# Half-precision adjacency path with its own cast buffer, and a separate exponential buffer with reordered normalisation, in a raw-Bass graph-attention + residual layer-norm kernel

A Trainium2 kernel in raw Bass, reviewed for correctness before it was run.

## The reference

~~~python
import numpy as np
import jax
import jax.numpy as jnp
def _softmax(x, axis=-1):
    return jax.nn.softmax(x, axis=axis)
def _gelu(x):
    return jax.nn.gelu(x, approximate=True)
def _silu(x):
    return jax.nn.silu(x)
def _sigmoid(x):
    return jax.nn.sigmoid(x)
def _layernorm(x, axis=-1, eps=1e-5):
    m = jnp.mean(x, axis=axis, keepdims=True)
    v = jnp.var(x, axis=axis, keepdims=True)
    return (x - m) / jnp.sqrt(v + eps)
def _scatter_add(tgt, idx, src, axis=0):
    return tgt.at[idx].add(src)
def _segment_sum(src, seg, n):
    return jax.ops.segment_sum(src, seg, n)
kernel_name = 'mk_adj_resnorm_d1_adj_1024_8e1f95'
def setup_inputs(seed: int = 0):
    np.random.seed(seed)
    _w = jnp.asarray
    def _rec_inputs():
        import jax
        import jax.numpy as jnp
        _gk = jax.random.key(seed)
        x = -0.0002928 + 1 * jax.random.normal(jax.random.fold_in(_gk, 1), (16, 1024, 1024), jnp.float32)
        _a = jax.random.bernoulli(jax.random.fold_in(_gk, 2), 0.03125, (16, 1024, 1024))
        _a = jnp.logical_or(_a, jnp.swapaxes(_a, -1, -2))
        _a = jnp.logical_or(_a, jnp.eye(1024, dtype=bool))
        adj = _a.astype(jnp.int32)
        return x, adj
    x, adj = _rec_inputs()
    def _L0_gnn_setup():
        import jax, jax.numpy as jnp
        import numpy as np
        NEG_INF = -9000000000000000.0
        ALPHA = 0.2
        H, F = (16, 64)
        key = jax.random.key(seed)
        k1, k2, k3, k4, k5 = jax.random.split(key, 5)
        B, N, D = (8, 512, 1024)
        h = jax.random.normal(k1, (B, N, D), dtype=jnp.float32)
        adj = jax.random.randint(k2, (B, N, N), 0, 2, dtype=jnp.int32)
        adj_weight = jax.random.uniform(k3, (B, N, N), dtype=jnp.float32)
        W = jax.random.normal(k4, (1, D, D), dtype=jnp.float32) * (1.414 * (6.0 / (2 * D)) ** 0.5)
        a = jax.random.normal(k5, (1, H, 2 * F, 1), dtype=jnp.float32) * 0.1
        return {'h': h, 'adj': adj, 'adj_weight': adj_weight, 'W': W, 'a': a}
    _L0_gnn_all = _L0_gnn_setup()
    _L0_gnn_in = {k: v for k, v in _L0_gnn_all.items() if k in ('W', 'a', )}
    del _L0_gnn_all
    return {
        "x": x,
        "adj": adj,
        "L0_gnn_W": _L0_gnn_in["W"],
        "L0_gnn_a": _L0_gnn_in["a"],
    }
def reference(x, adj, L0_gnn_W, L0_gnn_a):
    import jax
    import jax.numpy as jnp
    def _L0_gnn_ref(h, adj, adj_weight, W, a):
        import jax, jax.numpy as jnp
        import numpy as np
        NEG_INF = -9000000000000000.0
        ALPHA = 0.2
        H, F = (16, 64)
        B, N, D = h.shape
        Wh = jnp.matmul(h, W)
        Wh = Wh.reshape(B, N, H, F).transpose(0, 2, 1, 3)
        Wh1 = jnp.matmul(Wh, a[:, :, :F, :])
        Wh2 = jnp.matmul(Wh, a[:, :, F:, :])
        e = jax.nn.leaky_relu(Wh1 + Wh2, negative_slope=ALPHA)
        mask = (adj == 0)[:, None, :, :]
        att = jnp.where(mask, NEG_INF, e)
        att = jax.nn.softmax(att, axis=-1)
        att = att * adj_weight[:, None, :, :]
        h_prime = jnp.matmul(att, Wh)
        h_prime = h_prime.transpose(0, 2, 1, 3).reshape(B, N, H * F)
        return jax.nn.elu(h_prime)
    x = _layernorm(x + _L0_gnn_ref(x, adj, adj, L0_gnn_W, L0_gnn_a), axis=-1)
    return x
_drawn_inputs = setup_inputs
def setup_inputs(seed=0):
    import zlib
    import numpy as np
    out = dict(_drawn_inputs(seed))
    spreads = {}
    factors = {}
    for name, (base, spread) in spreads.items():
        noise = np.random.default_rng([zlib.crc32(name.encode()), seed]).standard_normal(out[name].shape)
        drawn = base * np.exp(spread * noise) if base else spread * noise
        out[name] = jnp.asarray(drawn.astype(out[name].dtype))
    for name, factor in factors.items():
        out[name] = (out[name] * factor).astype(out[name].dtype)
    return out
~~~

## The kernel before

This version passed the check below.

~~~python
from contextlib import ExitStack
import concourse.bass as bass
from concourse import mybir
F32 = mybir.dt.float32
F32R = mybir.dt.float32r
BF16 = mybir.dt.bfloat16
I32 = mybir.dt.int32
ALU = mybir.AluOpType
ACT = mybir.ActivationFunctionType
AX_X = mybir.AxisListType.X
P = 128
NEG_INF = -9000000000000000.0
LOWEST = -3.0e38
ALPHA = 0.2
EPS = 1e-5
def gat_resnorm_kernel(nc: bass.Bass, x: bass.AP, adj: bass.AP, w: bass.AP, a: bass.AP, out: bass.AP):
    B, N, D = x.shape
    H = a.shape[1]
    F = D // H
    TILES = N // P
    CHUNKS = D // P
    HALF = 512
    HALVES = D // HALF
    HH = H // HALVES
    BANKS = 4
    UNITS = 2 * TILES * HALVES
    SECOND = TILES * HALVES
    assert N == D and UNITS % BANKS == 0 and TILES == 8 and HALVES == 2
    with ExitStack() as ctx:
        def sb(name, shape, dt):
            return ctx.enter_context(nc.sbuf_tensor(name, shape, dt))
        def ps(name, shape, dt):
            return ctx.enter_context(nc.psum_tensor(name, shape, dt))
        def sem(name):
            return ctx.enter_context(nc.semaphore(name))
        w_hi = sb("w_hi", [P, CHUNKS, D], F32R)
        w_lo = sb("w_lo", [P, CHUNKS, D], F32R)
        wh_hi = sb("wh_hi", [P, TILES, D], F32R)
        wh_lo = sb("wh_lo", [P, TILES, D], F32R)
        adj_t = sb("adj_t", [P, TILES, N], F32R)
        xt_hi = sb("xt_hi", [P, 2, D], F32R)
        xt_lo = sb("xt_lo", [P, 2, D], F32R)
        x_in = sb("x_in", [P, 2, D], F32)
        adj_in = sb("adj_in", [P, N], F32)
        work = sb("work", [P, 3, D], F32)
        h_new = work[:, 0, :]
        rows = work[:, 1:3, :]
        a_sum = sb("a_sum", [P, D], F32)
        scrap = sb("scrap", [P, D], BF16)
        count_scrap = sb("count_scrap", [P, N], BF16)
        ident = sb("ident", [P, P], F32)
        score = sb("score", [P, TILES, H], F32)
        count = sb("count", [P, TILES], F32)
        absent = sb("absent", [P, TILES], F32)
        any_edge = sb("any_edge", [P, TILES], F32)
        all_edges = sb("all_edges", [P, TILES], F32)
        top = sb("top", [P, TILES, H], F32)
        below = sb("below", [P, 2, TILES, H], F32)
        weight = sb("weight", [P, 2, TILES, H], F32)
        total = sb("total", [P, TILES, H], F32)
        scale = sb("scale", [P, TILES, H], F32)
        row_sum = sb("row_sum", [P, 2], F32)
        neg_mean = sb("neg_mean", [P, 2], F32)
        sq_sum = sb("sq_sum", [P, 2], F32)
        variance = sb("variance", [P, 2], F32)
        rstd = sb("rstd", [P, 2], F32)
        shift = sb("shift", [P, 2], F32)
        per_feature = sb("per_feature", [P, 1], F32)
        eps = sb("eps", [P, 1], F32)
        minus_half = sb("minus_half", [P, 1], F32)
        acc = ps("acc", [P, BANKS, HALF], F32)
        xt_ps = ps("xt_ps", [P, CHUNKS, P], F32)
        adj_ps = ps("adj_ps", [P, TILES, P], F32)
        w_loaded = [sem(f"w_loaded{s}") for s in range(3)]
        w_split = sem("w_split")
        a_loaded = sem("a_loaded")
        a_summed = sem("a_summed")
        w_rounded = sem("w_rounded")
        zeroed = sem("zeroed")
        consts_ready = sem("consts_ready")
        x_loaded = [sem(f"x_loaded{s}") for s in range(2)]
        x_turned = sem("x_turned")
        xt_rounded = sem("xt_rounded")
        xt_split = sem("xt_split")
        adj_loaded = sem("adj_loaded")
        adj_cast = sem("adj_cast")
        adj_turned = sem("adj_turned")
        adj_t_ready = sem("adj_t_ready")
        adj_counted = sem("adj_counted")
        product_done = sem("product_done")
        bank_free = sem("bank_free")
        wh_rounded = sem("wh_rounded")
        wh_split = sem("wh_split")
        scored = sem("scored")
        exp_ready = sem("exp_ready")
        x_used = sem("x_used")
        relu_added = sem("relu_added")
        row_summed = sem("row_summed")
        mean_ready = sem("mean_ready")
        squares_ready = sem("squares_ready")
        below_ready = sem("below_ready")
        weight_ready = sem("weight_ready")
        dve_step = sem("dve_step")
        pool_step = sem("pool_step")
        act_step = sem("act_step")
        rstd_ready = sem("rstd_ready")
        normed = sem("normed")
        stored = [sem(f"stored{s}") for s in range(2)]
        x_rows = x.rearrange("b n d -> (b n) d")
        adj_rows = adj.rearrange("b n d -> (b n) d")
        out_rows = out.rearrange("b n d -> (b n) d")
        w_rows = w.rearrange("o k n -> (o k) n")
        a_row = a.rearrange("o h f l -> (o l) (h f)")
        block = ctx.enter_context(nc.Block())
        @block.sync
        def _(sp):
            def load_x(b, t, slot):
                sp.dma_start(x_in[:, slot, :], x_rows[bass.ds(b * N + t * P, P), :]).then_inc(x_loaded[slot], 16)
            def load_adj(b, t):
                sp.dma_start(adj_in[:, :].bitcast(I32), adj_rows[bass.ds(b * N + t * P, P), :])\
                  .then_inc(adj_loaded, 16)
            def load_w(c):
                sp.dma_start(work[:, c % 3, :], w_rows[c * P:(c + 1) * P, :]).then_inc(w_loaded[c % 3], 16)
            load_x(0, 0, 0)
            load_adj(0, 0)
            sp.dma_start(work[:, 1:3, :].rearrange("p t d -> p (t d)"),
                         a_row.to_broadcast([P, 2 * D])).then_inc(a_loaded, 16)
            load_w(0)
            sp.wait_ge(a_summed, 1)
            load_w(1)
            load_w(2)
            for c in range(3, CHUNKS):
                sp.wait_ge(w_split, c - 2)
                load_w(c)
            def graph(b, last):
                for t in range(TILES - 1):
                    if t != 1:
                        sp.wait_ge(x_turned, 8 * b + max(t, 1))
                    load_x(b, t + 1, t % 2)
                    sp.wait_ge(adj_turned, 8 * b + t + 1)
                    sp.wait_ge(adj_counted, 8 * b + t + 1)
                    load_adj(b, t + 1)
                if not last:
                    sp.wait_ge(adj_turned, 8 * b + TILES)
                    sp.wait_ge(adj_counted, 8 * b + TILES)
                    load_adj(b + 1, 0)
                for i in range(TILES - 1):
                    if i < 2:
                        sp.wait_ge(x_turned, 8 * b + TILES - 1 + i)
                    else:
                        sp.wait_ge(x_used, 8 * b + i - 1)
                    load_x(b, i, (i + 1) % 2)
                if not last:
                    sp.wait_ge(x_used, 8 * b + TILES - 2)
                    load_x(b + 1, 0, 0)
                sp.wait_ge(x_used, 8 * b + TILES - 1)
                load_x(b, TILES - 1, 1)
            with sp.Fori(0, B - 1) as b:
                graph(b, False)
            graph(B - 1, True)
        @block.tensor
        def _(pe):
            def turn_x(g, slot, loads, first=False):
                pe.wait_ge(x_loaded[slot], 16 * loads)
                if not first:
                    pe.wait_ge(xt_split, g)
                for c in range(CHUNKS):
                    last = nc.tensor.transpose(xt_ps[:, c, :], x_in[:, slot, c * P:(c + 1) * P], ident[:, :])
                last.then_inc(x_turned, 1)
            def turn_adj(b, t):
                pe.wait_ge(adj_cast, 8 * b + t + 1)
                if t:
                    pe.wait_ge(adj_t_ready, 8 * b + t)
                for j in range(TILES):
                    last = nc.tensor.transpose(adj_ps[:, j, :], adj_in[:, j * P:(j + 1) * P], ident[:, :])
                last.then_inc(adj_turned, 1)
            def make_wh(b, t, h):
                if True:
                    u = t * HALVES + h
                    cols = slice(h * HALF, (h + 1) * HALF)
                    pe.wait_ge(bank_free, UNITS * b + u + 1)
                    pe.wait_ge(xt_split, 8 * b + t + 1)
                    for c in range(CHUNKS):
                        if u == 0:
                            pe.wait_ge(w_split, c + 1)
                        hi = xt_hi[:, t % 2, c * P:(c + 1) * P]
                        lo = xt_lo[:, t % 2, c * P:(c + 1) * P]
                        bank = acc[:, u % BANKS, :]
                        nc.tensor.matmul(bank, lo, w_hi[:, c, cols], start=(c == 0), stop=False)
                        nc.tensor.matmul(bank, hi, w_lo[:, c, cols], start=False, stop=False)
                        last = nc.tensor.matmul(bank, hi, w_hi[:, c, cols], start=False, stop=(c == CHUNKS - 1))
                    last.then_inc(product_done, 1)
            def gather(b, i):
                pe.wait_ge(adj_t_ready, 8 * b + i + 1)
                for h in range(HALVES):
                    u = SECOND + i * HALVES + h
                    cols = slice(h * HALF, (h + 1) * HALF)
                    pe.wait_ge(bank_free, UNITS * b + u + 1)
                    for j in range(TILES):
                        if i == 0:
                            pe.wait_ge(wh_split, SECOND * b + j * HALVES + h + 1)
                        edges = adj_t[:, i, j * P:(j + 1) * P]
                        bank = acc[:, u % BANKS, :]
                        nc.tensor.matmul(bank, edges, wh_lo[:, j, cols], start=(j == 0), stop=False)
                        last = nc.tensor.matmul(bank, edges, wh_hi[:, j, cols], start=False, stop=(j == TILES - 1))
                    last.then_inc(product_done, 1)
            def graph(b, last):
                for t in range(TILES):
                    make_wh(b, t, 0)
                    if t < TILES - 1:
                        turn_x(8 * b + t + 1, t % 2, 8 * b + t // 2 + (2 if t % 2 == 0 else 1))
                    turn_adj(b, t)
                    make_wh(b, t, 1)
                for i in range(TILES):
                    if i == TILES - 1 and not last:
                        turn_x(8 * b + TILES, 0, 8 * b + 9)
                    gather(b, i)
            pe.wait_ge(consts_ready, 1)
            turn_x(0, 0, 1, first=True)
            with pe.Fori(0, B - 1) as b:
                graph(b, False)
            graph(B - 1, True)
        @block.scalar
        def _(act):
            def cast_adj(g):
                act.wait_ge(adj_loaded, 16 * (g + 1))
                nc.scalar.activation(adj_in[:, :], adj_in[:, :].bitcast(I32), ACT.Copy).then_inc(adj_cast, 1)
            def round_xt(g, slot):
                act.wait_ge(x_turned, g + 1)
                nc.scalar.activation(xt_hi[:, slot, :], xt_ps[:, :, :].rearrange("p c q -> p (c q)"), ACT.Copy)\
                    .then_inc(xt_rounded, 1)
            def round_wh(b, t, h):
                u = t * HALVES + h
                act.wait_ge(product_done, UNITS * b + u + 1)
                nc.scalar.activation(wh_hi[:, t, h * HALF:(h + 1) * HALF], acc[:, u % BANKS, :], ACT.Copy)\
                    .then_inc(wh_rounded, 1)
            def norm_squares(b, i):
                act.wait_ge(mean_ready, 8 * b + i + 1)
                nc.scalar.activation(scrap[:, :], rows[:, i % 2, :], ACT.Square, bias=neg_mean[:, i % 2:i % 2 + 1],
                                     accum_out=sq_sum[:, i % 2:i % 2 + 1]).then_inc(squares_ready, 1)
            def norm_store(b, i):
                s = i % 2
                act.wait_ge(rstd_ready, 8 * b + i + 1)
                nc.scalar.activation(rows[:, s, :], rows[:, s, :], ACT.Identity, bias=shift[:, s:s + 1],
                                     scale=rstd[:, s:s + 1]).then_inc(normed, 1)
                act.wait_ge(normed, 8 * b + i + 1)
                act.dma_start(out_rows[bass.ds(b * N + i * P, P), :], rows[:, s, :]).then_inc(stored[s], 16)
            def exp_neg_part(b, i, h):
                s = i % 2
                k = 16 * b + 2 * i + h
                part = rows[:, s, h * HALF:(h + 1) * HALF]
                act.wait_ge(bank_free, UNITS * b + SECOND + 2 * i + h + 1 + BANKS)
                nc.scalar.activation(part, h_new[:, h * HALF:(h + 1) * HALF], ACT.Relu, scale=-1.0)\
                    .then_inc(act_step, 1)
                act.wait_ge(act_step, k + 1)
                nc.scalar.activation(part, part, ACT.Exp, scale=-1.0).then_inc(exp_ready, 1)
            def graph(b, last):
                for t in range(TILES):
                    round_wh(b, t, 0)
                    if t < TILES - 1:
                        round_xt(8 * b + t + 1, (t + 1) % 2)
                    act.wait_ge(adj_turned, 8 * b + t + 1)
                    nc.scalar.activation(adj_t[:, t, :], adj_ps[:, :, :].rearrange("p j q -> p (j q)"), ACT.Copy)\
                        .then_inc(adj_t_ready, 1)
                    if t < TILES - 1 or not last:
                        cast_adj(8 * b + t + 1)
                    round_wh(b, t, 1)
                act.wait_ge(below_ready, b + 1)
                nc.scalar.activation(weight[:, :, :, :], below[:, :, :, :], ACT.Exp).then_inc(weight_ready, 1)
                for i in range(TILES):
                    if i == TILES - 1 and not last:
                        round_xt(8 * b + TILES, 0)
                    act.wait_ge(stored[i % 2], 64 * b + 16 * (i // 2) + 16)
                    exp_neg_part(b, i, 0)
                    if i:
                        norm_squares(b, i - 1)
                    exp_neg_part(b, i, 1)
                    if i:
                        norm_store(b, i - 1)
                norm_squares(b, TILES - 1)
                norm_store(b, TILES - 1)
            cast_adj(0)
            round_xt(0, 0)
            for c in range(CHUNKS):
                act.wait_ge(w_loaded[c % 3], 16 * (c // 3 + 1))
                nc.scalar.activation(w_hi[:, c, :], work[:, c % 3, :], ACT.Copy).then_inc(w_rounded, 1)
            act.wait_ge(w_split, CHUNKS)
            with act.Fori(0, B - 1) as b:
                graph(b, False)
            graph(B - 1, True)
            for s in range(2):
                act.wait_ge(stored[s], 16 * (B * TILES // 2 + 1))
        @block.vector
        def _(dve):
            def split_xt(g, slot):
                dve.wait_ge(xt_rounded, g + 1)
                nc.vector.tensor_tensor(xt_lo[:, slot, :], xt_ps[:, :, :].rearrange("p c q -> p (c q)"),
                                        xt_hi[:, slot, :].bitcast(F32), ALU.subtract).then_inc(xt_split, 1)
            def count_edges(b, t):
                dve.wait_ge(adj_cast, 8 * b + t + 1)
                if t:
                    dve.wait_ge(adj_counted, 8 * b + t)
                nc.vector.tensor_scalar(count_scrap[:, :], adj_in[:, :], 0.0, None, ALU.not_equal, ALU.add,
                                        accum_out=count[:, t:t + 1]).then_inc(adj_counted, 1)
            def split_wh(b, t, h):
                u = t * HALVES + h
                cols = slice(h * HALF, (h + 1) * HALF)
                bank = acc[:, u % BANKS, :]
                dve.wait_ge(wh_rounded, SECOND * b + u + 1)
                nc.vector.tensor_tensor(wh_lo[:, t, cols], bank, wh_hi[:, t, cols].bitcast(F32), ALU.subtract)\
                    .then_inc(wh_split, 1)
                nc.vector.tensor_tensor(h_new[:, cols], bank, a_sum[:, cols], ALU.mult).then_inc(bank_free, 1)
            def score_wh(b, t, h):
                u = t * HALVES + h
                dve.wait_ge(bank_free, UNITS * b + u + 1 + BANKS)
                nc.vector.tensor_reduce(score[:, t, h * HH:(h + 1) * HH],
                                        h_new[:, h * HALF:(h + 1) * HALF].rearrange("p (h f) -> p h f", f=F),
                                        AX_X, ALU.add).then_inc(scored, 1)
            STEPS = 16
            def row_factors(b):
                done = [0]
                def step(ins):
                    done[0] += 1
                    ins.then_inc(dve_step, 1)
                    dve.wait_ge(dve_step, STEPS * b + done[0])
                def per_head(v):
                    return v[:, :].unsqueeze(2).to_broadcast([P, TILES, H])
                e_part, n_part = below[:, 0, :, :], below[:, 1, :, :]
                p, q = weight[:, 0, :, :], weight[:, 1, :, :]
                dve.wait_ge(scored, SECOND * (b + 1))
                dve.wait_ge(adj_counted, 8 * (b + 1))
                step(nc.vector.scalar_tensor_tensor(out=score[:, :, :], in0=score[:, :, :], scalar=ALPHA,
                                                    in1=score[:, :, :], op0=ALU.mult, op1=ALU.max))
                step(nc.vector.tensor_scalar(any_edge[:, :], count[:, :], 0.0, None, ALU.is_gt))
                step(nc.vector.tensor_scalar(all_edges[:, :], count[:, :], float(N), None, ALU.is_ge))
                step(nc.vector.tensor_scalar(absent[:, :], count[:, :], -1.0, float(N), ALU.mult, ALU.add))
                step(nc.vector.tensor_tensor(score[:, :, :], score[:, :, :], per_head(any_edge), ALU.mult))
                step(nc.vector.tensor_scalar(any_edge[:, :], any_edge[:, :], -NEG_INF, NEG_INF, ALU.mult, ALU.add))
                step(nc.vector.tensor_tensor(score[:, :, :], score[:, :, :], per_head(any_edge), ALU.add))
                step(nc.vector.tensor_scalar(all_edges[:, :], all_edges[:, :], LOWEST, NEG_INF, ALU.mult, ALU.add))
                step(nc.vector.tensor_tensor(top[:, :, :], score[:, :, :], per_head(all_edges), ALU.max))
                step(nc.vector.tensor_tensor(e_part, score[:, :, :], top[:, :, :], ALU.subtract))
                step(nc.vector.tensor_scalar(n_part, top[:, :, :], -1.0, NEG_INF, ALU.mult, ALU.add))
                nc.vector.tensor_scalar(n_part, n_part, 0.0, None, ALU.min).then_inc(below_ready, 1)
                dve.wait_ge(weight_ready, b + 1)
                step(nc.vector.tensor_tensor(total[:, :, :], p, per_head(count), ALU.mult))
                step(nc.vector.tensor_tensor(q, q, per_head(absent), ALU.mult))
                step(nc.vector.tensor_tensor(total[:, :, :], total[:, :, :], q, ALU.add))
                step(nc.vector.reciprocal(total[:, :, :], total[:, :, :]))
                nc.vector.tensor_tensor(scale[:, :, :], p, total[:, :, :], ALU.mult).then_inc(dve_step, 1)
                dve.wait_ge(dve_step, STEPS * b + done[0] + 1)
                assert done[0] + 1 == STEPS
            nc.vector.memset(per_feature[:, :], 1.0 / D).then_inc(stored[0], 16)
            nc.vector.memset(eps[:, :], EPS).then_inc(stored[1], 16)
            nc.vector.memset(minus_half[:, :], -0.5).then_inc(bank_free, BANKS)
            dve.wait_ge(a_loaded, 16)
            pair = work[:, 1:3, :].rearrange("p t (h s f) -> p (t h) s f", s=2, f=F)
            nc.vector.tensor_tensor(a_sum[:, :].rearrange("p (h f) -> p h f", f=F), pair[:, :, 0, :],
                                    pair[:, :, 1, :], ALU.add).then_inc(a_summed, 1)
            split_xt(0, 0)
            for c in range(CHUNKS):
                dve.wait_ge(w_rounded, c + 1)
                nc.vector.tensor_tensor(w_lo[:, c, :], work[:, c % 3, :], w_hi[:, c, :].bitcast(F32),
                                        ALU.subtract).then_inc(w_split, 1)
            dve.wait_ge(w_split, CHUNKS)
            def graph(b, last):
                for t in range(TILES):
                    split_wh(b, t, 0)
                    score_wh(b, t, 0)
                    if t < TILES - 1:
                        split_xt(8 * b + t + 1, (t + 1) % 2)
                    count_edges(b, t)
                    split_wh(b, t, 1)
                    score_wh(b, t, 1)
                row_factors(b)
                for i in range(TILES):
                    s = i % 2
                    if i == TILES - 1 and not last:
                        split_xt(8 * b + TILES, 0)
                    for h in range(HALVES):
                        u = SECOND + i * HALVES + h
                        dve.wait_ge(product_done, UNITS * b + u + 1)
                        nc.vector.tensor_tensor(
                            h_new[:, h * HALF:(h + 1) * HALF].rearrange("p (h f) -> p h f", f=F),
                            acc[:, u % BANKS, :].rearrange("p (h f) -> p h f", f=F),
                            scale[:, i, h * HH:(h + 1) * HH].unsqueeze(2).to_broadcast([P, HH, F]),
                            ALU.mult).then_inc(bank_free, 1)
                    n = TILES - 1 + i if i < TILES - 1 else 2 * TILES - 1
                    slot = n % 2
                    loads = 8 * b + n // 2 + (2 if n % 2 == 0 else 1)
                    dve.wait_ge(bank_free, UNITS * b + SECOND + 2 * i + 2 + BANKS)
                    dve.wait_ge(x_loaded[slot], 16 * loads)
                    nc.vector.scalar_tensor_tensor(out=x_in[:, slot, :], in0=h_new, scalar=0.0,
                                                   in1=x_in[:, slot, :], op0=ALU.max, op1=ALU.add)\
                        .then_inc(relu_added, 1)
                    dve.wait_ge(relu_added, 8 * b + i + 1)
                    dve.wait_ge(exp_ready, 16 * b + 2 * i + 2)
                    nc.vector.scalar_tensor_tensor(out=rows[:, s, :], in0=rows[:, s, :], scalar=-1.0,
                                                   in1=x_in[:, slot, :], op0=ALU.add, op1=ALU.add,
                                                   accum_out=row_sum[:, s:s + 1]).then_inc(x_used, 1)
                    dve.wait_ge(x_used, 8 * b + i + 1)
                    nc.vector.tensor_scalar(neg_mean[:, s:s + 1], row_sum[:, s:s + 1], -1.0 / D, None, ALU.mult)\
                        .then_inc(mean_ready, 1)
            with dve.Fori(0, B - 1) as b:
                graph(b, False)
            graph(B - 1, True)
        @block.gpsimd
        def _(pool):
            nc.gpsimd.memset(ident[:, :], 0.0).then_inc(zeroed, 1)
            pool.wait_ge(zeroed, 1)
            nc.gpsimd.affine_select(out=ident[:, :], in_=ident[:, :], compare_op=ALU.not_equal, fill=1.0,
                                    base=0, pattern=[[-1, P]], channel_multiplier=1).then_inc(consts_ready, 1)
            pool.wait_ge(bank_free, BANKS)
            def tile(g, s):
                one = slice(s, s + 1)
                pool.wait_ge(squares_ready, g + 1)
                nc.gpsimd.tensor_tensor(variance[:, one], sq_sum[:, one], per_feature[:, :], ALU.mult)\
                    .then_inc(pool_step, 1)
                pool.wait_ge(pool_step, 3 * g + 1)
                nc.gpsimd.tensor_tensor(variance[:, one], variance[:, one], eps[:, :], ALU.add)\
                    .then_inc(pool_step, 1)
                pool.wait_ge(pool_step, 3 * g + 2)
                nc.gpsimd.tensor_tensor(rstd[:, one], variance[:, one], minus_half[:, :], ALU.pow)\
                    .then_inc(pool_step, 1)
                pool.wait_ge(pool_step, 3 * g + 3)
                nc.gpsimd.tensor_tensor(shift[:, one], neg_mean[:, one], rstd[:, one], ALU.mult)\
                    .then_inc(rstd_ready, 1)
            with pool.Fori(0, B * TILES, 2) as g:
                tile(g, 0)
                tile(g + 1, 1)
def kernel(x, adj, L0_gnn_W, L0_gnn_a):
    import numpy as _np
    import concourse.bacc as _bacc
    from concourse import mybir as _mybir
    from concourse.bass_utils import run_bass_kernel_spmd as _run
    nc = _bacc.Bacc("TRN2", target_bir_lowering=False, num_devices=1, dynamic_dma_scratch_size=4096)
    arrays, args = {}, []
    for name, value in (("x", x), ("adj", adj), ("W", L0_gnn_W), ("a", L0_gnn_a)):
        v = _np.ascontiguousarray(value)
        arrays[f"in_{name}"] = v
        args.append(nc.dram_tensor(f"in_{name}", v.shape, _mybir.dt.from_np(v.dtype), kind="ExternalInput").ap())
    args.append(nc.dram_tensor("out", arrays["in_x"].shape, _mybir.dt.float32, kind="ExternalOutput").ap())
    gat_resnorm_kernel(nc, *args)
    r = _run(nc, [arrays], core_ids=[0])
    return r.results[0]["out"]
~~~

## The change

The adjacency tile is cast from int32 into a new fp16 tile, `adj_h`. The PE then transposes 2-byte data, `adj_ps` takes one PSUM bank, and `adj_in` can be reloaded as soon as the cast has read it. The ELU's exponential part moves out of the output rows into `exps`, so ScalarE no longer waits for an old store before it starts the next tile; VectorE takes that wait just before it writes `rows`. ScalarE's normalisation steps are reordered to shorten the chain between tiles. `x_used` gets one initial increment, so that the reload of slot 1 at the start of a graph can wait for the previous graph's last tile.

~~~diff
--- before.py
+++ after.py
@@ -3,8 +3,9 @@
 from concourse import mybir
 F32 = mybir.dt.float32
 F32R = mybir.dt.float32r
 BF16 = mybir.dt.bfloat16
+F16 = mybir.dt.float16
 I32 = mybir.dt.int32
 ALU = mybir.AluOpType
 ACT = mybir.ActivationFunctionType
 AX_X = mybir.AxisListType.X
@@ -40,16 +41,19 @@
         adj_t = sb("adj_t", [P, TILES, N], F32R)
         xt_hi = sb("xt_hi", [P, 2, D], F32R)
         xt_lo = sb("xt_lo", [P, 2, D], F32R)
         x_in = sb("x_in", [P, 2, D], F32)
-        adj_in = sb("adj_in", [P, N], F32)
-        work = sb("work", [P, 3, D], F32)
+        adj_in = sb("adj_in", [P, N], I32)
+        adj_h = sb("adj_h", [P, N], F16)
+        work = sb("work", [P, 4, D], F32)
         h_new = work[:, 0, :]
         rows = work[:, 1:3, :]
+        exps = work[:, 3, :]
         a_sum = sb("a_sum", [P, D], F32)
         scrap = sb("scrap", [P, D], BF16)
         count_scrap = sb("count_scrap", [P, N], BF16)
         ident = sb("ident", [P, P], F32)
+        ident_h = sb("ident_h", [P, P], F16)
         score = sb("score", [P, TILES, H], F32)
         count = sb("count", [P, TILES], F32)
         absent = sb("absent", [P, TILES], F32)
         any_edge = sb("any_edge", [P, TILES], F32)
@@ -69,9 +73,9 @@
         eps = sb("eps", [P, 1], F32)
         minus_half = sb("minus_half", [P, 1], F32)
         acc = ps("acc", [P, BANKS, HALF], F32)
         xt_ps = ps("xt_ps", [P, CHUNKS, P], F32)
-        adj_ps = ps("adj_ps", [P, TILES, P], F32)
+        adj_ps = ps("adj_ps", [P, TILES, P], F16)
         w_loaded = [sem(f"w_loaded{s}") for s in range(3)]
         w_split = sem("w_split")
         a_loaded = sem("a_loaded")
         a_summed = sem("a_summed")
@@ -116,9 +120,9 @@
         def _(sp):
             def load_x(b, t, slot):
                 sp.dma_start(x_in[:, slot, :], x_rows[bass.ds(b * N + t * P, P), :]).then_inc(x_loaded[slot], 16)
             def load_adj(b, t):
-                sp.dma_start(adj_in[:, :].bitcast(I32), adj_rows[bass.ds(b * N + t * P, P), :])\
+                sp.dma_start(adj_in[:, :], adj_rows[bass.ds(b * N + t * P, P), :])\
                   .then_inc(adj_loaded, 16)
             def load_w(c):
                 sp.dma_start(work[:, c % 3, :], w_rows[c * P:(c + 1) * P, :]).then_inc(w_loaded[c % 3], 16)
             load_x(0, 0, 0)
@@ -133,28 +137,28 @@
                 sp.wait_ge(w_split, c - 2)
                 load_w(c)
             def graph(b, last):
                 for t in range(TILES - 1):
-                    if t != 1:
+                    if t == 1:
+                        sp.wait_ge(x_used, 8 * b + 1)
+                    else:
                         sp.wait_ge(x_turned, 8 * b + max(t, 1))
                     load_x(b, t + 1, t % 2)
-                    sp.wait_ge(adj_turned, 8 * b + t + 1)
-                    sp.wait_ge(adj_counted, 8 * b + t + 1)
+                    sp.wait_ge(adj_cast, 8 * b + t + 1)
                     load_adj(b, t + 1)
                 if not last:
-                    sp.wait_ge(adj_turned, 8 * b + TILES)
-                    sp.wait_ge(adj_counted, 8 * b + TILES)
+                    sp.wait_ge(adj_cast, 8 * b + TILES)
                     load_adj(b + 1, 0)
                 for i in range(TILES - 1):
                     if i < 2:
                         sp.wait_ge(x_turned, 8 * b + TILES - 1 + i)
                     else:
-                        sp.wait_ge(x_used, 8 * b + i - 1)
+                        sp.wait_ge(x_used, 8 * b + i)
                     load_x(b, i, (i + 1) % 2)
                 if not last:
-                    sp.wait_ge(x_used, 8 * b + TILES - 2)
+                    sp.wait_ge(x_used, 8 * b + TILES - 1)
                     load_x(b + 1, 0, 0)
-                sp.wait_ge(x_used, 8 * b + TILES - 1)
+                sp.wait_ge(x_used, 8 * b + TILES)
                 load_x(b, TILES - 1, 1)
             with sp.Fori(0, B - 1) as b:
                 graph(b, False)
             graph(B - 1, True)
@@ -171,9 +175,9 @@
                 pe.wait_ge(adj_cast, 8 * b + t + 1)
                 if t:
                     pe.wait_ge(adj_t_ready, 8 * b + t)
                 for j in range(TILES):
-                    last = nc.tensor.transpose(adj_ps[:, j, :], adj_in[:, j * P:(j + 1) * P], ident[:, :])
+                    last = nc.tensor.transpose(adj_ps[:, j, :], adj_h[:, j * P:(j + 1) * P], ident_h[:, :])
                 last.then_inc(adj_turned, 1)
             def make_wh(b, t, h):
                 if True:
                     u = t * HALVES + h
@@ -214,18 +218,20 @@
                 for i in range(TILES):
                     if i == TILES - 1 and not last:
                         turn_x(8 * b + TILES, 0, 8 * b + 9)
                     gather(b, i)
-            pe.wait_ge(consts_ready, 1)
+            pe.wait_ge(consts_ready, 2)
             turn_x(0, 0, 1, first=True)
             with pe.Fori(0, B - 1) as b:
                 graph(b, False)
             graph(B - 1, True)
         @block.scalar
         def _(act):
-            def cast_adj(g):
+            def cast_adj(g, first=False):
                 act.wait_ge(adj_loaded, 16 * (g + 1))
-                nc.scalar.activation(adj_in[:, :], adj_in[:, :].bitcast(I32), ACT.Copy).then_inc(adj_cast, 1)
+                if not first:
+                    act.wait_ge(adj_counted, g)
+                nc.scalar.activation(adj_h[:, :], adj_in[:, :], ACT.Copy).then_inc(adj_cast, 1)
             def round_xt(g, slot):
                 act.wait_ge(x_turned, g + 1)
                 nc.scalar.activation(xt_hi[:, slot, :], xt_ps[:, :, :].rearrange("p c q -> p (c q)"), ACT.Copy)\
                     .then_inc(xt_rounded, 1)
@@ -245,11 +251,10 @@
                                      scale=rstd[:, s:s + 1]).then_inc(normed, 1)
                 act.wait_ge(normed, 8 * b + i + 1)
                 act.dma_start(out_rows[bass.ds(b * N + i * P, P), :], rows[:, s, :]).then_inc(stored[s], 16)
             def exp_neg_part(b, i, h):
-                s = i % 2
                 k = 16 * b + 2 * i + h
-                part = rows[:, s, h * HALF:(h + 1) * HALF]
+                part = exps[:, h * HALF:(h + 1) * HALF]
                 act.wait_ge(bank_free, UNITS * b + SECOND + 2 * i + h + 1 + BANKS)
                 nc.scalar.activation(part, h_new[:, h * HALF:(h + 1) * HALF], ACT.Relu, scale=-1.0)\
                     .then_inc(act_step, 1)
                 act.wait_ge(act_step, k + 1)
@@ -269,18 +274,15 @@
                 nc.scalar.activation(weight[:, :, :, :], below[:, :, :, :], ACT.Exp).then_inc(weight_ready, 1)
                 for i in range(TILES):
                     if i == TILES - 1 and not last:
                         round_xt(8 * b + TILES, 0)
-                    act.wait_ge(stored[i % 2], 64 * b + 16 * (i // 2) + 16)
                     exp_neg_part(b, i, 0)
                     if i:
-                        norm_squares(b, i - 1)
+                        norm_store(b, i - 1)
                     exp_neg_part(b, i, 1)
-                    if i:
-                        norm_store(b, i - 1)
-                norm_squares(b, TILES - 1)
+                    norm_squares(b, i)
                 norm_store(b, TILES - 1)
-            cast_adj(0)
+            cast_adj(0, first=True)
             round_xt(0, 0)
             for c in range(CHUNKS):
                 act.wait_ge(w_loaded[c % 3], 16 * (c // 3 + 1))
                 nc.scalar.activation(w_hi[:, c, :], work[:, c % 3, :], ACT.Copy).then_inc(w_rounded, 1)
@@ -299,9 +301,9 @@
             def count_edges(b, t):
                 dve.wait_ge(adj_cast, 8 * b + t + 1)
                 if t:
                     dve.wait_ge(adj_counted, 8 * b + t)
-                nc.vector.tensor_scalar(count_scrap[:, :], adj_in[:, :], 0.0, None, ALU.not_equal, ALU.add,
+                nc.vector.tensor_scalar(count_scrap[:, :], adj_h[:, :], 0.0, None, ALU.not_equal, ALU.add,
                                         accum_out=count[:, t:t + 1]).then_inc(adj_counted, 1)
             def split_wh(b, t, h):
                 u = t * HALVES + h
                 cols = slice(h * HALF, (h + 1) * HALF)
@@ -349,8 +351,9 @@
                 step(nc.vector.reciprocal(total[:, :, :], total[:, :, :]))
                 nc.vector.tensor_tensor(scale[:, :, :], p, total[:, :, :], ALU.mult).then_inc(dve_step, 1)
                 dve.wait_ge(dve_step, STEPS * b + done[0] + 1)
                 assert done[0] + 1 == STEPS
+            nc.vector.memset(neg_mean[:, :], 0.0).then_inc(x_used, 1)
             nc.vector.memset(per_feature[:, :], 1.0 / D).then_inc(stored[0], 16)
             nc.vector.memset(eps[:, :], EPS).then_inc(stored[1], 16)
             nc.vector.memset(minus_half[:, :], -0.5).then_inc(bank_free, BANKS)
             dve.wait_ge(a_loaded, 16)
@@ -394,23 +397,26 @@
                                                    in1=x_in[:, slot, :], op0=ALU.max, op1=ALU.add)\
                         .then_inc(relu_added, 1)
                     dve.wait_ge(relu_added, 8 * b + i + 1)
                     dve.wait_ge(exp_ready, 16 * b + 2 * i + 2)
-                    nc.vector.scalar_tensor_tensor(out=rows[:, s, :], in0=rows[:, s, :], scalar=-1.0,
+                    dve.wait_ge(stored[s], 64 * b + 16 * (i // 2) + 16)
+                    nc.vector.scalar_tensor_tensor(out=rows[:, s, :], in0=exps, scalar=-1.0,
                                                    in1=x_in[:, slot, :], op0=ALU.add, op1=ALU.add,
                                                    accum_out=row_sum[:, s:s + 1]).then_inc(x_used, 1)
-                    dve.wait_ge(x_used, 8 * b + i + 1)
+                    dve.wait_ge(x_used, 8 * b + i + 2)
                     nc.vector.tensor_scalar(neg_mean[:, s:s + 1], row_sum[:, s:s + 1], -1.0 / D, None, ALU.mult)\
                         .then_inc(mean_ready, 1)
             with dve.Fori(0, B - 1) as b:
                 graph(b, False)
             graph(B - 1, True)
         @block.gpsimd
         def _(pool):
             nc.gpsimd.memset(ident[:, :], 0.0).then_inc(zeroed, 1)
-            pool.wait_ge(zeroed, 1)
-            nc.gpsimd.affine_select(out=ident[:, :], in_=ident[:, :], compare_op=ALU.not_equal, fill=1.0,
-                                    base=0, pattern=[[-1, P]], channel_multiplier=1).then_inc(consts_ready, 1)
+            nc.gpsimd.memset(ident_h[:, :], 0.0).then_inc(zeroed, 1)
+            pool.wait_ge(zeroed, 2)
+            for m in (ident, ident_h):
+                nc.gpsimd.affine_select(out=m[:, :], in_=m[:, :], compare_op=ALU.not_equal, fill=1.0,
+                                        base=0, pattern=[[-1, P]], channel_multiplier=1).then_inc(consts_ready, 1)
             pool.wait_ge(bank_free, BANKS)
             def tile(g, s):
                 one = slice(s, s + 1)
                 pool.wait_ge(squares_ready, g + 1)
~~~

## The check

The check is the build for the chip, then a run in the instruction-level simulator with its race detector on. The run must end, and the outputs must be finite and agree with the reference within bounds. The ways it can end:

A. it passes
B. a data race: two accesses to the same memory (SBUF, PSUM or DRAM) that nothing orders, a PSUM bank conflict among them
C. a semaphore race: a wait that different increments can meet, or an increment or clear that is not ordered with a wait and can change what the wait sees
D. deadlock or hang: instructions wait on each other for ever, whether the build finds the cycle, the simulator stops, or the run times out
E. NaN or inf turns up in an output or on the way
F. wrong values: finite, but they differ from the reference by more than the check allows
G. a read of memory that was never written or still holds another tile's data, or an access out of bounds
H. the build refuses the kernel: no space, an operand or instruction that the hardware rules do not allow, or a check of the builder such as low-precision accumulation
I. the chip stops the program with an error

## The review, before the run

**`x_used`, shifted by one.** The `neg_mean` memset adds 1, so after tile i of graph b the count is 8b+i+2.
- In the second pass, `load_x(b, i, ...)` for i ≥ 2 waits for 8b+i, which is tile i-2, the last user of that slot.
- `load_x(b + 1, 0, 0)` waits for 8b+7: tile 5, slot 0. `load_x(b, TILES - 1, 1)` waits for 8b+8: tile 6, slot 1.
- VectorE's own wait is 8b+i+2. All four sites moved together. At tile 0 that wait also orders the memset before the first `neg_mean` write.
- The new `sp.wait_ge(x_used, 8 * b + 1)` at t = 1 is needed. The old `adj_counted` wait implied that VectorE had left the previous graph; `adj_cast` does not. At b = 0 the memset satisfies it. Tile 7 of graph b-1 needs nothing that SP issues later, so there is no cycle.

**`adj_in` and `adj_h`.** Only ScalarE's cast reads `adj_in`, and every reload waits for `adj_cast` of the tile it replaces.
- `adj_h` is read by the PE and VectorE. Before cast 8b+t+1, ScalarE has passed `act.wait_ge(adj_turned, 8 * b + t + 1)` and then `act.wait_ge(adj_counted, g)` with g = 8b+t+1. Both readers are closed, across graphs too.
- The count of tile t needs only cast t and work ScalarE issued earlier (`round_wh(b,t,0)`, `round_xt`), so the new wait closes no cycle.

**`exps`.** ScalarE overwrites it for tile i after `bank_free` from VectorE's multiply of tile i. That multiply follows VectorE's `x_used` wait for tile i-1, so the old read has finished. VectorE reads `exps` after `exp_ready` reaches 16b+2i+2, which means both halves are written. No byte is read unwritten.

**`rows` and `stored`.** Before tile i, slot s has had 4b + i//2 stores plus the initial 16, exactly 64b+16(i//2)+16.
- Each later store on a slot follows VectorE's wait for the earlier one, so two DMAs never share the semaphore in flight.
- The memset's 16 is consumed by VectorE's wait before the first store can start.
- That wait also protects `neg_mean[s]`: Pool's `shift` and ScalarE's Square for tile i-2 precede its store.

**ScalarE order.** `norm_squares(b, i)` needs the mean of tile i, which needs both exp halves, already issued. `norm_store(b, i-1)` needs Pool's result from squares issued one iteration earlier. VectorE's tile i needs store i-2, issued in iteration i-1. `scrap` and `sq_sum` reuse is separated by the `rstd_ready` wait. At i = 7, `round_xt` depends on a load gated by tile 5, so it does not block.

**PSUM.** `acc` takes 4 banks, `xt_ps` 2 and `adj_ps` exactly one (8×128×2 = 2048 bytes): 7 of 8. The PE waits for `adj_t_ready` before rewriting, or for the gather waits across graphs. Input, identity and output are all fp16. The Trainium skill's PSUM page says 2-byte transposes write word pairs correctly when runs are even and word-aligned; each run here is 128 elements at a multiple of 256 bytes.

**Constants.** Two memsets reach `zeroed` = 2, and two selects reach `consts_ready` = 2, which the PE waits for.

**Numerics.** 0 and 1 are exact in fp16. The count still accumulates into fp32. `exps - 1 + (x + relu)` is the same sum as before.

**Least trusted: SBUF space.** Five 32 KiB tensors (163840), x buffers (24576), `adj_in` (4096), `adj_h` (2048), `work` (16384), `a_sum` (4096), two scraps (4096), identities (768) and about 4.2 KiB of statistics come to about 224200 bytes per partition. The SBUF page gives 224 KiB active; the kernel asks for 4096 bytes of DMA scratch, leaving about 225100. Padding the small vectors to 32 bytes still leaves about 700 bytes. It is tight, but it fits.

Chances: A 88%, B 3%, C 1%, D 2%, E 0.5%, F 1%, G 0.5%, H 3.5%, I 0.5%.
Forecast: A.

## The result

The version passed the check.

## Which parts matter

Each of these was run through the same check:

- the change without its part at lines 137 to 175 (from `if t != 1:`) of the kernel before: was refused by the build ("AssertionError: matmul: lhsT has dtype dt.int32 and rhs dt.float32; when either input is float32 or float32r both must have the same dtype (the compiler back end fails NEFF generation with NCC_IBIR034 "Mixing of 32-bit and non-32-bit Matmult inputs not supported"); tensor_copy one operand into a tile of the other's dtype /   line 165, in gat_resnorm_kernel: @block.tensor /   line 225, in _: graph(b, False)")
- the change without its part at lines 353 to 412 (from `nc.vector.memset(per_feature[:, :], 1.0 / D).then_inc(stored[0], 16)`) of the kernel before: deadlocked ("DeadlockException: Deadlock detected! / simulate(): machine quiescent with 24 timeline(s) still parked — deadlock: /   core 0 I-2146: parked on SemWait { wait: SyncWait { sync_type: semaphore, id: 111, ant_name: Some("x_turned"), wait_mode: sem_ge_imm, wait_value: Some(1), wait_reg: None }, receive_overhead_ns: 8 }")

## Why

The whole version ran to the end with the race detector on and matched the reference. The riskiest places hold by counts in the code.

**`x_used` moved by one.** `nc.vector.memset(neg_mean[:, :], 0.0).then_inc(x_used, 1)` makes the count 8b+i+2 after tile i of graph b.
- Tile 7 of graph b-1 therefore brings it to 8b+1, which is what `sp.wait_ge(x_used, 8 * b + 1)` asks for before slot 1 is reloaded with tile 2.
- That wait replaces an order which the old `adj_counted` wait gave. `adj_cast` does not give it: `cast_adj(8b)` is issued in the first phase of graph b-1. `x_turned` does not either: turn 8b stands before `gather(b-1, 7)` on the PE.
- Without it, the DMA into slot 1 would be unordered with VectorE's last tile of graph b-1 (not run).
- At b = 0 the wait asks for 1, which the memset alone supplies. Without the memset, SP would stop there (not run on its own).
- The later waits, 8b+i, 8b+7 and 8b+8, each name the last user of the slot they reload. One left at its old value would release the load one tile early (not run).

**`adj_in` and `adj_h`.** The cast is the only reader of `adj_in`, and SP waits for `adj_cast` before each reload. `adj_h` has two readers, the PE and VectorE. ScalarE waits on `adj_turned` before the next cast, and on `adj_counted` through `act.wait_ge(adj_counted, g)`. Dropping the second would let a cast overwrite a tile that VectorE still counts (not run).

**`exps` and `rows`.** VectorE reads `exps` only after `exp_ready` covers both halves. It waits on `x_used` before the next tile's multiply, whose `bank_free` releases ScalarE's next write. VectorE's `stored[s]` wait asks for 64b+16(i//2)+16: the seed of 16 plus the 4b + i//2 earlier stores of that slot. So the store of tile i-2 has landed before `rows[:, s, :]` is rewritten.

**ScalarE order.** `norm_squares(b, i)` stands after both `exp_neg_part` calls of tile i, so the mean it waits for can be produced. `norm_store(b, i - 1)` follows squares issued one trip earlier.

**The run without lines 137 to 175.** This part holds the SP waits and the adjacency transpose. Without it the transpose again reads `adj_in`, now int32, against the fp32 `ident`, and the build refuses the mixed types. That run shows that the transpose cannot keep reading `adj_in` against `ident` once `adj_in` is int32. It shows nothing about the SP waits.

**The run without lines 353 to 412.** Pool keeps its single `affine_select`, so `consts_ready` stops at 1. On the PE, `pe.wait_ge(consts_ready, 2)` stands before `turn_x(0, 0, 1, first=True)`, whose last transpose would bring `x_turned` to 1. The message does not name the engine, but the timeline parked on `x_turned` at 1 fits ScalarE's `round_xt(0, 0)`. SP's first wait in `graph` stands behind `sp.wait_ge(w_split, c - 2)`, and `w_split` cannot rise before ScalarE has passed `round_xt(0, 0)`. ScalarE waits for the PE, and the PE waits for Pool. This run decides the constants pair only.

**Not settled.** No run isolates the `x_used` seed, the shifted SP waits, the `adj_counted` wait or the moved `stored` wait. For those the evidence is the clean full run and the counts above. SBUF space is settled only in that the build accepted it.

## On a chip

The simulator pass does not show how the chip places the fp16 transposes in `adj_ps`. The Trainium skill's PSUM page says 2-byte transposes write word pairs, which land correctly for even, word-aligned runs such as the 128-element ones in this code. Any gain in speed rests on nothing shown.

## The review in hindsight

The forecast was right. The deciding step was the count "after tile i of graph b the count is 8b+i+2", carried through every SP wait and through VectorE's own wait. With it went the observation that `adj_cast`, unlike the old `adj_counted` wait, does not show that VectorE has left the previous graph. The `stored` arithmetic and the two-reader check on `adj_h` closed two other places where a race could sit.

The constants were given one line, "Two memsets reach `zeroed` = 2, and two selects reach `consts_ready` = 2"; the run that deadlocked shows that this pairing carries weight. The place named as least trusted, SBUF space, was worked out to about 700 spare bytes with padding, and the build accepted the kernel. There is no real flaw to name.

## What to carry to other kernels

When a semaphore gets an extra initial increment, recompute every wait on it on every engine, and check what the first trip asks for. When a wait is replaced by an earlier event, ask which other orders the old wait carried by implication, and add a wait for each. A threshold that goes up needs its extra producer in the same change: here a wait for 2 with one increment parked the machine. When a tile's dtype changes, check every matmul or transpose that reads it, because the build refuses a float32 or float32r input beside one of another dtype.
